# A change to a kernel

A Trainium2 kernel in raw Bass. Each change is traced through the code before it is run; then its result is given, and at the end why.

## The inputs

From the reference program:

~~~python
kernel_name = 'mk_adaln_ffn_d2_seqx_r8_23f270'
~~~

The reference program's inputs, by name, type and shape:

~~~text
x: float32 [2, 512, 128]
cond_1024: float32 [2, 128]
mask_Bx1x1xS_ff0: float32 [2, 1, 1, 512]
L0_cond_c_attn_w: float32 [128, 384]
L0_cond_c_attn_b: float32 [384]
L0_cond_c_proj_w: float32 [128, 128]
L0_cond_c_proj_b: float32 [128]
L0_cond_uk_w: float32 [128, 128]
L0_cond_uk_b: float32 [128]
L0_cond_uv_w: float32 [128, 128]
L0_cond_uv_b: float32 [128]
L0_ffn_expert_tokens: float32 [8, 128]
L0_ffn_W1: float32 [8, 128, 512]
L0_ffn_b1: float32 [8, 512]
L0_ffn_W2: float32 [8, 512, 512]
L0_ffn_b2: float32 [8, 512]
L0_ffn_W3: float32 [8, 512, 128]
L0_ffn_b3: float32 [8, 128]
L1_cond_weight: float32 [1, 128, 128, 1]
L1_ffn_gate_w: float32 [128, 8]
L1_ffn_c_fc: float32 [8, 128, 512]
L1_ffn_fc_bias: float32 [8, 1, 512]
L1_ffn_c_proj: float32 [8, 512, 128]
L1_ffn_proj_bias: float32 [8, 1, 128]
~~~

## The kernel

This version passes the check below. Parts that the changes do not touch are left out, as marked.

~~~python
from contextlib import ExitStack
import concourse.bass as bass
from concourse import mybir
ALU = mybir.AluOpType
ACT = mybir.ActivationFunctionType
F32 = mybir.dt.float32
BF16 = mybir.dt.bfloat16
F16 = mybir.dt.float16
I32 = mybir.dt.int32
U32 = mybir.dt.uint32
AX_X = mybir.AxisListType.X
P = 128
B, S, D = 2, 512, 128
R = S // P
H, HD = 16, 8
G = 4
NG = H // G
KC = S // P
E = 8
HID = 512
HC = HID // P
SM_SCALE = float(HD) ** -0.5
MASKED = -30000.0
Q_PART = (0, 0, 1, 1, 0, 2)
K_PART = (0, 1, 0, 1, 2, 0)
PROD_ROWS = len(Q_PART) * HD
MASK_ROW = PROD_ROWS
MAX_ROW = MASK_ROW + 3
ROWS = MAX_ROW + 3
IMG = 32
SLOTS0 = B * S
NB = (2 * B * S + E * (P - 1)) // P
CAP = int(1.25 * B * S * 2 / E)
CT = -(-CAP // P)
LAST = CAP - (CT - 1) * P
ZERO_COLS = 2048
IN_UP = 16.0
W_UP = 128.0
DOWN = 1.0 / (IN_UP * W_UP)
PRODUCTS = ((0, 0), (0, 1), (1, 0))
W_TILES = HC * HC + 2 * HC
W_RING = 4
LEAD = 3
PAIRS = (NB - LEAD - 4) // 2
REST = LEAD + 2 * PAIRS
DUMP1 = E * CAP
ROW_B1, ROW_B2, ROW_FC, ROW_QKV, ROW_PROJ, ROW_UK, ROW_UV, ROW_ET, ROW_IMG = (
    0, E * HC, 2 * E * HC, 3 * E * HC, 3 * E * HC + 3, 3 * E * HC + 4, 3 * E * HC + 5,
    3 * E * HC + 6, 3 * E * HC + 6 + E)
N_ROWS = ROW_IMG + B
def score_units():
    out = []
    for kc in range(KC):
        heads = 1 if kc < 2 else kc if kc == 2 else 4
        out += [(kc, heads, j) for j in range(0, G, heads)]
    return out
UNITS = score_units()
NU = len(UNITS)
P_RING = 8
LAG = 2
def build(nc, x, cond, mask, attn_w, attn_b, proj_w, proj_b, uk_w, uk_b, uv_w, uv_b,
          et, W1, b1, W2, b2, W3, b3, l1w, gate_w, c_fc, fc_b, c_proj, pr_b, out):
    ctx = ExitStack()
    with ctx:
        def dram(name, shape, dt):
            return nc.dram_tensor(name, shape, dt).ap()
        def sem(name):
            return ctx.enter_context(nc.semaphore(name))
# ... lines 69 to 72 left out
        x1_d = dram("x1_slots", (DUMP1 + P, D), F32)
        y1_d = dram("y1_slots", (DUMP1 + P, D), F32)
        def sb(name, shape, dt=F32, stack=ctx):
            return stack.enter_context(nc.sbuf_tensor(name, shape, dt))
        w2_sb = [[[sb(f"w2_sb{k}{m}{q}", [P, E * P], F16) for q in range(2)] for m in range(HC)]
                 for k in range(HC)]
        w_ring = [sb(f"w_ring{n}", [P, E, P]) for n in range(W_RING)]
        x_sb = sb("x_sb", [P, B, R, D])
        a_sb = sb("a_sb", [P, B, R, D])
        a16_sb = sb("a16_sb", [P, B, R, 2, D], F16)
        ident = sb("ident", [P, P])
        identh = sb("identh", [P, P], F16)
        identb = sb("identb", [P, P], BF16)
# ... lines 86 to 125 left out
        with ExitStack() as at:
            with ExitStack() as pre:
                early = sb("early", [P, 4, H, 32], F32, pre)
                hsel, place, onec, vplace = (early[:, n] for n in range(4))
                k32 = sb("k32", [P, B, IMG + S], F32, pre)
                xT = sb("xT", [P, B, S], F32, pre)
                q32 = sb("q32", [P, B, S], F32, pre)
                part = sb("part", [P, 2, 3, IMG + S], BF16, pre)
                wqkv = sb("wqkv", [P, 3 * D], F32, pre)
                zeros = sb("zeros", [P, ZERO_COLS], F32, pre)[:, :]
                res = sb("res", [P, 2, IMG + S], F32, pre)
                lw_sb, sq_sb, uk_sb, uv_sb, ukT, uvT = (
                    sb(n, [P, P], F32, pre)[:, :] for n in ("lw", "sq", "uk", "uv", "ukT", "uvT"))
            p_ring = sb("p_ring", [P, P_RING, S], F32, at)
            o_sb = sb("o_sb", [P, B * NG, S], F32, at)
            qb = sb("qb", [ROWS, 2, G, S], BF16, at)
            kb = sb("kb", [ROWS, 2, G, IMG + S], BF16, at)
            onT = sb("onT", [P, B, R, P], F32, at)
            aT = sb("aT", [P, B, R, P], F32, at)
            rows_sb = sb("rows_sb", [P, D], F32, at)
            vb_bc = sb("vb_bc", [P, D], F32, at)
            proj_sb = sb("proj_sb", [P, D], F32, at)
            cond_bc = sb("cond_bc", [P, B, D], F32, at)
            nrm = sb("nrm", [P, B, 8], F32, at)
            mask_sb = sb("mask_sb", [B, S], F32, at)
            mres = sb("mres", [B, S], F32, at)
            mpart = sb("mpart", [B, 3, S], BF16, at)
            mrowone = sb("mrowone", [H, 3, IMG + S], BF16, at)
            mrowzero = sb("mrowzero", [H, 3, IMG], BF16, at)
            causal_a = sb("causal_a", [P, P], BF16, at)
            causal_b = sb("causal_b", [P, P], BF16, at)
            hmask = sb("hmask", [P, H], F32, at)
            v_sb = sb("v_sb", [P, B, KC, H, HD + 1], F32, at)
            vimg = sb("vimg", [P, B], F32, at)
            kimg_bd = sb("kimg_bd", [P, B, H], F32, at)
            vimg_bd = sb("vimg_bd", [P, B, H, 32], F32, at)
            simg = sb("simg", [P, B, KC, H], F32, at)
            pimg = sb("pimg", [P, 2, S], F32, at)
            mA = sb("mA", [P, B, KC, H], F32, at)
            negm = sb("negm", [P, KC, G], F32, at)
            mr = sb("mr", [P, KC, G], F32, at)
            mp = sb("mp", [P, KC, 3, G], BF16, at)
            mrow = sb("mrow", [3 * G, 2, S], BF16, at)
            qa = sb("qa", [MAX_ROW, 2, G, S], BF16, at)
            ka = sb("ka", [MAX_ROW, 2, G, IMG + S], BF16, at)
            rden = sb("rden", [P, H], F32, at)
            on_sb = sb("on_sb", [P, 2, H, HD], F32, at)
        w1_sb = [[sb(f"w1_sb{m}{q}", [P, E * P], F16) for q in range(2)] for m in range(HC)]
        w3_sb = [[sb(f"w3_sb{k}{q}", [P, E * P], F16) for q in range(2)] for k in range(HC)]
        b3_sb = sb("b3_sb", [P, E * D])
        fc_sb = sb("fc_sb", [P, E, HID])
        cp_sb = sb("cp_sb", [P, E, HC, D])
        prb_sb = sb("prb_sb", [P, E, D])
        back = sb("back", [P, B, R, 2, D])
# ... lines 180 to 187 left out
        tg = sb("tg", [P, 2, CT, D])
        tgT = sb("tgT", [P, 2, CAP])
        hT = sb("hT", [P, 2, HC, CAP])
        z_sb = sb("z_sb", [P, 2, CT, D])
        def sems(names):
            return [sem(n) for n in names.split()]
        (x_in, rows_in, wqkv_in, uk_in, cond_in, mask_in, misc_in, b3_in, w_up, w_hi, w_lo, l1w_in,
         zero_out, const_out) = sems(
            "x_in rows_in wqkv_in uk_in cond_in mask_in misc_in b3_in w_up w_hi w_lo l1w_in "
            "zero_out const_out")
        w_in = [sem(f"w_in{n}") for n in range(W_RING)]
        pool_step, dve_step, act_step, consts, zeroed = sems("pool_step dve_step act_step consts zeroed")
        (xT_done, xT_ready, cols_done, cols_ready, img_done, img_ready, qkv_done, qkv_ready, hi_ready,
         mid_ready, parts_ready, v_done, v_ready, simg_done, simg_ready, vimg_done, vimg_ready,
         var_ready, sqrt_ready, wc_ready, wcT_done, wcT_ready, mask_ready, kbd_ready, vplace_ready) = sems(
# ... lines 203 to 205 left out
        rows_out = [sem(f"rows_out{n}") for n in range(2 * B)]
        krest_out = [sem(f"krest_out{b}") for b in range(B)]
        a_done, a_used, m_parts, s_done, exp_done, pv_done, o_ready, cnt_ready, slot_ready, tab_ready, row0_ready = sems(
            "a_done a_used m_parts s_done exp_done pv_done o_ready cnt_ready slot_ready tab_ready row0_ready")
# ... lines 210 to 228 left out
        def stepper(eng, stepped):
            steps = 0
            def step(ins):
                nonlocal steps
                steps += 1
                ins.then_inc(stepped, 1)
                eng.wait_ge(stepped, steps)
            return step
        groups = B * NG
        def a_pieces(n):
            out = [("score", n, t, hp) for t in range(KC) for hp in range(G // 2)] if n < groups else []
            if 1 <= n <= groups:
                out.insert(2, ("maxT", n - 1))
            return out
        def s_pieces(n):
            return [("s", n, k) for k in range(NU + 1)]
        def chunk_units(kc):
            return [k + 1 for k, u in enumerate(UNITS) if u[0] == kc]
        def b_pieces():
            out = [[] for _ in range(groups + 1)]
            for c in range(groups * KC + 1):
                n, kc = divmod(c, KC)
                if c < groups * KC:
                    units = ([0] if kc == 0 else []) + chunk_units(kc)
                    out[n] += [("s", n, k) for k in units]
                if c:
                    out[n] += [("pv", *divmod(c - 1, KC))]
            out[groups - 1] += out.pop()
            return out
        def tail(b):
            out = [("on", b, 0), ("on", b, 1), ("onT", b, 0), ("on", b, 2), ("onT", b, 1), ("on", b, 3),
                   ("onT", b, 2), ("onT", b, 3)]
            return out + [("aT", b), ("route", b), ("a", b), ("count", b)]
        def merged(one, two):
            at = sorted([((i + 0.5) / len(one), 0, p) for i, p in enumerate(one)]
                        + [((i + 0.5) / len(two), 1, p) for i, p in enumerate(two)], key=lambda q: q[:2])
            return [p for _, _, p in at]
        by_group = b_pieces()
        schedule = []
        for n in range(groups + LAG):
            first = a_pieces(n) if n < groups + 1 else []
            if n == groups + LAG - 1:
                first = first + tail(0)
            schedule += merged(first, by_group[n - LAG] if n >= LAG else [])
        schedule += tail(1) + [("total",)]
        a_order = [p for p in schedule if p[0] not in ("s", "pv")]
        a_at = {p: i for i, p in enumerate(a_order)}
        pair = [ctx.enter_context(nc.psum_tensor(f"pair{n}", [P, 2, 512], F32)) for n in range(2)]
        single = [ctx.enter_context(nc.psum_tensor(f"bank{n}", [P, 512], F32)) for n in range(4, 8)]
        def bank(n):
            return pair[n // 2][:, n % 2, :] if n < 4 else single[n - 4][:, :]
        def a_bank(piece):
            return pair[a_at[piece] % 2]
        def s_index(n, k):
            return n * (NU + 1) + k
        def p_index(n, k):
            return n * NU + k - 1
        def chunk_of(w):
            n, k = divmod(w, NU)
            return n * KC + UNITS[k][0]
        def block_of(j, c):
            return 2 * j + c, c % 2, j + c // 2
        def later(count, least):
            return not isinstance(count, int) or count >= least
        def table(eng, row, first, n):
            _, values = nc.values_load_multi_w_load_instructions(
                tab[0:1, row, bass.ds(first, n)], engines=[eng], min_val=0,
                max_val=(E - 1) if row == 0 else E * SLOTS0 - P,
                skip_runtime_bounds_check_because="the table's values are clamped when it is made")
            return values
        w2_tiles = [(k, m) for k in range(HC) for m in range(HC)]
        def w_tile(n):
            cols_of = lambda c: slice(c * P, (c + 1) * P)
            if n < HC * HC:
                k, m = w2_tiles[n]
                return W2[:, cols_of(k), cols_of(m)], w2_sb[k][m]
            if n < HC * HC + HC:
                return W1[:, :, cols_of(n - HC * HC)], w1_sb[n - HC * HC]
            k = n - HC * HC - HC
            return W3[:, cols_of(k), :], w3_sb[k]
        width = ZERO_COLS // D
# ... lines 310 to 312 left out
        def _(sp):
            sp.dma_start(x_sb[:, :, :, :], x.rearrange("b (p r) d -> p b r d", r=R)).then_inc(x_in, 16)
            for at_row, n, src in (
                    (ROW_B1, E * HC, b1.rearrange("e (c p) -> (e c) p", p=P)),
# ... lines 317 to 323 left out
                    (ROW_IMG, B, cond)):
                sp.dma_start(rows_sb[at_row:at_row + n, :], src).then_inc(rows_in, 16)
            def store_parts(b):
                for i in range(2):
                    n = 2 * b + i
                    sp.wait_ge(parts_ready, n + 1)
                    rows, which = (k_rows_d[b], K_PART) if i else (q_rows_d[b], Q_PART)
                    width = IMG + S if i else S
                    for c, m in enumerate(which):
                        sp.dma_start(rows[c * HD:(c + 1) * HD].rearrange("d h t -> h d t"),
                                     part[:, i, m, 0:width]).then_inc(rows_out[n], 16)
            sp.wait_ge(consts, 1)
            for b in range(B):
                sp.dma_start(q_rows_d[b][MASK_ROW:MAX_ROW].rearrange("r h t -> h r t"),
                             mrowone[:, :, IMG:]).then_inc(krest_out[b], 16)
                sp.dma_start(k_rows_d[b][MAX_ROW:ROWS].rearrange("r h t -> h r t"),
                             mrowone[:, :, :]).then_inc(krest_out[b], 16)
                sp.dma_start(k_rows_d[b][MASK_ROW:MAX_ROW, :, 0:IMG].rearrange("r h t -> h r t"),
                             mrowzero[:, :, :]).then_inc(krest_out[b], 16)
            sp.wait_ge(mask_ready, 1)
            for b in range(B):
# ... lines 345 to 348 left out
            def rows_stored(b):
                sp.wait_ge(rows_out[2 * b], 16 * len(Q_PART))
                sp.wait_ge(rows_out[2 * b + 1], 16 * len(K_PART))
                sp.wait_ge(krest_out[b], 16 * 6)
            def load_a(n):
                b, g = divmod(n, NG)
                if n >= 2:
                    sp.wait_ge(a_done, a_at[("score", n - 2, KC - 1, G // 2 - 1)] + 1)
                sp.dma_start(qa[:, n % 2], q_rows_d[b][:, g * G:(g + 1) * G, :]).then_inc(qka_in[n % 2], 16)
                sp.dma_start(ka[:, n % 2], k_rows_d[b][0:MAX_ROW, g * G:(g + 1) * G, :]
                             ).then_inc(qka_in[n % 2], 16)
            def load_b(n):
                b, g = divmod(n, NG)
                if n >= 2:
                    sp.wait_ge(s_done, s_index(n - 1, 0))
                sp.dma_start(qb[0:MAX_ROW, n % 2], q_rows_d[b][:, g * G:(g + 1) * G, :]
                             ).then_inc(qkb_in[n % 2], 16)
                sp.dma_start(kb[:, n % 2], k_rows_d[b][:, g * G:(g + 1) * G, :]).then_inc(qkb_in[n % 2], 16)
                sp.wait_ge(a_used, a_at[("maxT", n)] + 1)
                for m in range(3):
                    sp.dma_start(qb[MAX_ROW + m:MAX_ROW + m + 1, n % 2], mrow[m * G:(m + 1) * G, n % 2, :]
                                 ).then_inc(qkb_in[n % 2], 16)
# ... lines 371 to 383 left out
            def load_block(j, c, first):
                i, s, _ = block_of(j, c)
                if later(i, 2):
                    sp.wait_ge(tx_done, i - 1)
                sp.dma_start(xg[:, s].rearrange("p q d -> p (q d)"), x0_d[bass.ds(first, P), :]
                             ).then_inc(xg_in[s], 16)
            def store_block(j, c):
                i, s, _ = block_of(j, c)
                sp.wait_ge(y_ready, i + 1)
                sp.dma_start(y0_d[bass.ds(i * P, P), :], y_sb[:, s, :]).then_inc(y_out[s], 16)
# ... lines 394 to 412 left out
            def load_expert(e):
                if e >= 2:
                    sp.wait_ge(tt_done, e - 1)
                whole = e * CAP + (CT - 1) * P
                sp.dma_start(tg[:, e % 2, 0:CT - 1], x1_d[e * CAP:whole, :]
                             .rearrange("(c p) d -> p c d", p=P)).then_inc(tg_in[e % 2], 16)
                sp.dma_start(tg[0:LAST, e % 2, CT - 1], x1_d[whole:whole + LAST, :]
                             ).then_inc(tg_in[e % 2], 16)
            def store_expert(e):
                sp.wait_ge(z_ready, e + 1)
                whole = e * CAP + (CT - 1) * P
                sp.dma_start(y1_d[e * CAP:whole, :].rearrange("(c p) d -> p c d", p=P),
                             z_sb[:, e % 2, 0:CT - 1, :]).then_inc(z_out[e % 2], 16)
                sp.dma_start(y1_d[whole:whole + LAST, :], z_sb[0:LAST, e % 2, CT - 1, :]
                             ).then_inc(z_out[e % 2], 16)
# ... lines 428 to 439 left out
        def _(pool):
# ... lines 441 to 479 left out
            for n in range(E * SLOTS0 // P // width):
                pool.dma_start(x0_clear[n], zeros.bitcast(F16)).then_inc(zero_out, 16)
            x1_clear = x1_d[0:DUMP1].rearrange("(p w) d -> p (w d)", p=P)
            half = DUMP1 // P * D // 2
# ... lines 484 to 487 left out
            def load_weights(n):
                if n >= W_RING:
                    pool.wait_ge(w_lo, n - W_RING + 1)
                pool.dma_start(w_ring[n % W_RING][:, :, :], w_tile(n)[0].rearrange("e p n -> p e n")
                               ).then_inc(w_in[n % W_RING], 16)
            def low_part(n):
                pool.wait_ge(w_hi, n + 1)
                _, (hi, lo) = w_tile(n)
                pool.tensor_tensor(lo[:, :], w_ring[n % W_RING][:, :, :].rearrange("p e n -> p (e n)"),
                                   hi[:, :], ALU.subtract).then_inc(w_lo, 1)
                if n + W_RING < W_TILES:
                    load_weights(n + W_RING)
            for n in range(W_RING):
                load_weights(n)
            for n in range(HC * HC):
                low_part(n)
            def parts16(b, r):
                return a16_sb[:, b, r].rearrange("p q d -> p (q d)")
            def dispatch(b, rows, slots, dst, signal):
                for r in range(R):
                    for k in range(2):
                        pool.indirect_dma_start(
                            dst, bass.IndirectOffsetOnAxis(ap=slots[:, k, b, r:r + 1], axis=0),
                            rows(b, r), None).then_inc(signal, 16)
            pool.wait_ge(slot_ready, 1)
            dispatch(0, parts16, slot0, x0_d, sent0)
            for n in range(HC * HC, W_TILES):
                low_part(n)
            pool.dma_start(b3_sb[:, :], b3.rearrange("e d -> (e d)").partition_broadcast(P)
                           ).then_inc(b3_in, 16)
            pool.wait_ge(slot_ready, 2)
            dispatch(1, parts16, slot0, x0_d, sent0)
            pool.wait_ge(a_used, len(a_order))
            pool.dma_start(fc_sb[:, :, :], c_fc.rearrange("e p n -> p e n")).then_inc(l1w_in, 16)
            pool.dma_start(cp_sb[:, :, :, :], c_proj.rearrange("e (c p) n -> p e c n", p=P)
                           ).then_inc(l1w_in, 16)
            pool.dma_start(prb_sb[:, :, :].rearrange("p e d -> p (e d)"),
                           pr_b.rearrange("e o d -> (e o d)").partition_broadcast(P)).then_inc(l1w_in, 16)
            def collect(slots, src, signals):
                for b in range(B):
                    for r in range(R):
                        for k in range(2):
                            pool.indirect_dma_start(
                                back[:, b, r, k, :], None, src,
                                bass.IndirectOffsetOnAxis(ap=slots[:, k, b, r:r + 1], axis=0)
                            ).then_inc(signals[b * R + r], 16)
# ... lines 534 to 544 left out
        def _(act):
            act.dma_start(wqkv[:, :], attn_w).then_inc(wqkv_in, 16)
            act.dma_start(uk_sb, uk_w).then_inc(uk_in, 16)
            act.dma_start(uv_sb, uv_w).then_inc(uk_in, 16)
            act.dma_start(vb_bc[:, :], attn_b[2 * D:3 * D].partition_broadcast(P)).then_inc(misc_in, 16)
            act.dma_start(lw_sb, l1w.rearrange("a o i c -> (a o) (i c)")).then_inc(cond_in, 16)
            for b in range(B):
                act.dma_start(cond_bc[:, b, :], cond[b].partition_broadcast(P)).then_inc(cond_in, 16)
            act.dma_start(mask_sb[:, :], mask.rearrange("b i j s -> (b i j) s")).then_inc(mask_in, 16)
            act.dma_start(proj_sb[:, :], proj_w).then_inc(misc_in, 16)
            act.dma_start(projb_bc[:, :], proj_b.partition_broadcast(P)).then_inc(misc_in, 16)
            act.dma_start(gate_sb[:, :], gate_w).then_inc(misc_in, 16)
            act.wait_ge(var_ready, 1)
            act.activation(nrm[:, :, 2], nrm[:, :, 1], ACT.Sqrt).then_inc(sqrt_ready, 1)
            for n in range(2 * B):
                b, i = divmod(n, 2)
                w = IMG + S if i else S
                src = k32[:, b, :] if i else q32[:, b, :]
                act.wait_ge(qkv_ready, n + 1)
                if n >= 2:
                    act.wait_ge(rows_out[n - 2], 16 * len(Q_PART))
                act.copy(part[:, i, 0, 0:w], src).then_inc(hi_ready, 1)
                act.wait_ge(mid_ready, n + 1)
                act.copy(part[:, i, 1, 0:w], res[:, i, 0:w]).then_inc(act_step, 1)
            def high_part(n):
                act.wait_ge(w_in[n % W_RING], 16 * (n // W_RING + 1))
                tile = w_ring[n % W_RING][:, :, :].rearrange("p e n -> p (e n)")
                act.activation(tile, tile, ACT.Copy, scale=W_UP).then_inc(w_up, 1)
                act.wait_ge(w_up, n + 1)
                act.copy(w_tile(n)[1][0][:, :], tile).then_inc(w_hi, 1)
            act.wait_ge(zero_out, 16 * n_clear)
            act.wait_ge(parts_ready, 2 * B)
            for piece in schedule:
                if piece[0] != "s":
                    continue
                _, n, k = piece
                v = s_index(n, k)
                if v % 4 == 1 and v // 4 < HC * HC:
                    high_part(v // 4)
                act.wait_ge(s_done, v + 1)
                if k == 0:
                    if n >= 2:
                        act.wait_ge(pv_done, (n - 2) * KC + 1)
                    act.activation(pimg[:, n % 2, :], bank(4 + v % 3), ACT.Exp).then_inc(exp_done, 1)
                    continue
                w = p_index(n, k)
                if w >= P_RING:
                    act.wait_ge(pv_done, chunk_of(w - P_RING) + 1)
                kc, heads, _ = UNITS[k - 1]
                width = heads * (S - kc * P)
                act.activation(p_ring[:, w % P_RING, 0:width], bank(4 + v % 3)[:, 0:width], ACT.Exp
                               ).then_inc(exp_done, 1)
            act.wait_ge(pv_done, groups * KC)
            for n in range(HC * HC, HC * HC + HC):
                high_part(n)
            act.wait_ge(a_done, a_at[("on", B - 1, R - 1)] + 1)
            for n in range(HC * HC + HC, W_TILES):
                high_part(n)
            def hidden_units(i, e, got, to, bias_row, done):
                for c in range(HC):
                    ins = act.activation(to[:, c * P:(c + 1) * P], got[:, c * P:(c + 1) * P], ACT.Gelu,
                                         bias=cols[:, bass.ds(e * HC + (bias_row + c), 1)], scale=DOWN)
                ins.then_inc(done, 1)
            def gelu1(j, c, e):
                i, s, _ = block_of(j, c)
                act.wait_ge(mm1_done, i + 1)
                if later(i, 1):
                    act.wait_ge(h1_ready, i)
                hidden_units(i, e, bank(1 + s), h32[:, 0], ROW_B1, gelu1_done)
            def gelu2(j, c, e):
                i, s, _ = block_of(j, c)
                act.wait_ge(mm2_done, i + 1)
                if later(i, 1):
                    act.wait_ge(h2_ready, i)
                hidden_units(i, e, bank(3 + s), h32[:, 1], ROW_B2, gelu2_done)
            act.wait_ge(tab_ready, 1)
            act.wait_ge(a_used, len(a_order))
            of = table(mybir.EngineType.Activation, 0, 0, LEAD + 1)
            gelu1(0, 0, of[0])
# ... lines 624 to 647 left out
        def _(pe):
# ... lines 649 to 701 left out
            def score(n, t, hp):
                b, g = divmod(n, NG)
                pe.wait_ge(qka_in[n % 2], 32 * (n // 2 + 1))
                n_keys = (t + 1) * P
                for i in range(2):
                    j = 2 * hp + i
                    to = a_bank(("score", n, t, hp))[:, i, :]
                    mm(to[:, 0:n_keys], qa[:, n % 2, j, t * P:(t + 1) * P],
                       ka[:, n % 2, j, IMG:IMG + n_keys], start=True, stop=False)
                    ins = mm(to[:, t * P:n_keys], identb[:, :], causal_a[:, :], start=False, stop=True)
                return ins
# ... lines 713 to 750 left out
            for piece in schedule:
# ... lines 752 to 758 left out
                if a_at[piece] >= 2:
                    pe.wait_ge(a_used, a_at[piece] - 1)
                to = a_bank(piece)[:, 0, :]
                if kind == "score":
# ... lines 763 to 767 left out
                        ins = tr(to[0:3 * G, t * P:(t + 1) * P], mp[:, t, :, :].rearrange("p m h -> p (m h)"),
                                 identb[:, :])
                elif kind == "on":
                    b, r = arg
                    pe.wait_ge(o_ready, (b + 1) * NG)
                    for g in range(NG):
                        ins = tr(to[:, g * P:(g + 1) * P], o_sb[:, b * NG + g, r::R], ident[:, :])
                elif kind == "onT":
                    b, r = arg
                    pe.wait_ge(a_used, a_at[("on", b, r)] + 1)
                    ins = tr(to[:, 0:P], on_sb[:, r % 2].rearrange("p h d -> p (h d)"), ident[:, :])
                elif kind == "aT":
                    b, = arg
                    pe.wait_ge(misc_in, 64)
                    pe.wait_ge(a_used, a_at[("onT", b, R - 1)] + 1)
                    ins = mm(to, proj_sb[:, :], onT[:, b].rearrange("p r q -> p (r q)"), start=True, stop=True)
                elif kind == "a":
# ... lines 785 to 788 left out
                elif kind == "route":
                    b, = arg
                    pe.wait_ge(a_used, a_at[("aT", b)] + 1)
                    for r in range(R):
                        ins = mm(to[:, r * E:(r + 1) * E], aT[:, b, r, :], cols[:, ROW_ET:ROW_ET + E],
# ... lines 794 to 804 left out
            def transpose_x(j, c):
                i, s, turn = block_of(j, c)
                pe.wait_ge(xg_in[s], 16 * (turn + 1))
                if later(i, 1):
                    pe.wait_ge(xgT_ready, i)
                to = bank(0).bitcast(F16)
                for q in range(2):
                    ins = tr(to[:, q * P:(q + 1) * P], xg[:, s, q, :], identh[:, :])
                ins.then_inc(tx_done, 1)
            def first_layer(j, c, e):
                i, s, _ = block_of(j, c)
                pe.wait_ge(xgT_ready, i + 1)
                if later(i, 2):
                    pe.wait_ge(gelu1_done, i - 1)
                for m in range(HC):
                    for n, (wq, xq) in enumerate(PRODUCTS):
                        ins = mm(bank(1 + s)[:, m * P:(m + 1) * P], w1_sb[m][wq][:, bass.ds(e * P, P)],
                                 xgT[:, s, xq, :], start=(n == 0), stop=(n == len(PRODUCTS) - 1))
                ins.then_inc(mm1_done, 1)
            def second_layer(j, c, e):
                i, s, _ = block_of(j, c)
                pe.wait_ge(h1_ready, i + 1)
                if later(i, 2):
                    pe.wait_ge(gelu2_done, i - 1)
                for m in range(HC):
                    for k in range(HC):
                        for n, (wq, hq) in enumerate(PRODUCTS):
                            ins = mm(bank(3 + s)[:, m * P:(m + 1) * P], w2_sb[k][m][wq][:, bass.ds(e * P, P)],
                                     h1[:, s, hq, k * P:(k + 1) * P], start=(k == 0 and n == 0),
                                     stop=(k == HC - 1 and n == len(PRODUCTS) - 1))
                ins.then_inc(mm2_done, 1)
            def third_layer(j, c, e):
                i, s, _ = block_of(j, c)
                pe.wait_ge(h2_ready, i + 1)
                if later(i, 1):
                    pe.wait_ge(y_ready, i)
                for k in range(HC):
                    for n, (wq, hq) in enumerate(PRODUCTS):
                        ins = mm(bank(5)[:, 0:D], h2[:, s, hq, k * P:(k + 1) * P],
                                 w3_sb[k][wq][:, bass.ds(e * P, P)], start=(k == 0 and n == 0),
                                 stop=(k == HC - 1 and n == len(PRODUCTS) - 1))
                ins.then_inc(mm3_done, 1)
            pe.wait_ge(tab_ready, 1)
            pe.wait_ge(a_used, len(a_order))
            pe.wait_ge(w_lo, W_TILES - HC)
            of = table(mybir.EngineType.PE, 0, 0, LEAD + 1)
            transpose_x(0, 0)
            transpose_x(0, 1)
            first_layer(0, 0, of[0])
            for i in range(LEAD):
                transpose_x(0, i + 2)
                first_layer(0, i + 1, of[i + 1])
                second_layer(0, i, of[i])
                if i == 0:
                    pe.wait_ge(w_lo, W_TILES)
                if i:
                    third_layer(0, i - 1, of[i - 1])
            with pe.Fori(0, PAIRS) as j:
                of = table(mybir.EngineType.PE, 0, 2 * j + (LEAD - 1), 4)
                for n in range(2):
                    transpose_x(j, LEAD + n + 2)
# ... lines 866 to 900 left out
            def transpose_t(e):
                pe.wait_ge(tg_in[e % 2], 32 * (e // 2 + 1))
                if e >= 2:
                    pe.wait_ge(tgT_ready, e - 1)
                for c in range(CT):
                    k = P if c < CT - 1 else LAST
                    ins = tr(bank(e % 2)[:, c * P:c * P + k], tg[0:k, e % 2, c, :], ident[0:k, 0:k])
                ins.then_inc(tt_done, 1)
            def hidden(e):
                pe.wait_ge(tgT_ready, e + 1)
                for c in range(HC):
                    n = e * HC + c
                    if n >= 2:
                        pe.wait_ge(hT_ready, n - 1)
                    mm(bank(2 + c % 2)[:, 0:CAP], fc_sb[:, e, c * P:(c + 1) * P], tgT[:, e % 2, :],
                       start=True, stop=True).then_inc(fc_done, 1)
            def project(e):
                pe.wait_ge(hT_ready, (e + 1) * HC)
                if e >= 2:
                    pe.wait_ge(z_ready, e - 1)
                for t in range(CT):
                    k = P if t < CT - 1 else LAST
                    for c in range(HC):
                        ins = mm(bank(4 + e % 2)[0:k, t * P:t * P + D], hT[:, e % 2, c, t * P:t * P + k],
                                 cp_sb[:, e, c, :], start=(c == 0), stop=(c == HC - 1))
                ins.then_inc(z_done, 1)
# ... lines 927 to 937 left out
        def _(dve):
# ... lines 939 to 961 left out
            copy(ukT, bank(2)[:, P:2 * P])
            copy(uvT, bank(2)[:, 2 * P:3 * P]).then_inc(cols_ready, 1)
            dve.wait_ge(cols_ready, 1)
            def qkv(n):
                b, i = divmod(n, 2)
                dve.wait_ge(qkv_done, n + 1)
                if i == 0:
                    ts(q32[:, b, :], bank(4 + n), cols[:, ROW_QKV:ROW_QKV + 1], SM_SCALE, ALU.add, ALU.mult
                       ).then_inc(qkv_ready, 1)
                else:
                    ts(k32[:, b, IMG:], bank(4 + n), cols[:, ROW_QKV + 1:ROW_QKV + 2], None, ALU.add
                       ).then_inc(qkv_ready, 1)
            def residue(n):
                b, i = divmod(n, 2)
                w = IMG + S if i else S
                src = k32[:, b, :] if i else q32[:, b, :]
                dve.wait_ge(hi_ready, n + 1)
                tt(res[:, i, 0:w], src, part[:, i, 0, 0:w], ALU.subtract).then_inc(mid_ready, 1)
            def last_part(n):
                b, i = divmod(n, 2)
                w = IMG + S if i else S
                dve.wait_ge(act_step, n + 1)
                tt(part[:, i, 2, 0:w], res[:, i, 0:w], part[:, i, 1, 0:w], ALU.subtract
                   ).then_inc(parts_ready, 1)
            qkv(0)
            dve.wait_ge(img_done, 1)
            dve.memset(k32[:, :, 0:IMG], 0.0)
            step(ts(vimg[:, :], bank(3)[:, B:2 * B], cols[:, ROW_UV:ROW_UV + 1], None, ALU.add))
            step(ts(k32[:, :, 0], bank(3)[:, 0:B], cols[:, ROW_UK:ROW_UK + 1], None, ALU.add))
# ... lines 991 to 1033 left out
            def maxima(n):
                b, g = divmod(n, NG)
                mine = slice(g * G, (g + 1) * G)
                dve.wait_ge(a_used, a_at[("score", n, KC - 1, G // 2 - 1)] + 1)
                if n:
                    dve.wait_ge(a_done, a_at[("maxT", n - 1)] + 1)
                step(tt(mr[:, :, :], mA[:, b, :, mine], simg[:, b, :, mine], ALU.max))
                step(ts(negm[:, :, :], mr[:, :, :], -1.0, None, ALU.mult))
                step(copy(mp[:, :, 0, :], negm[:, :, :]))
                step(tt(mr[:, :, :], negm[:, :, :], mp[:, :, 0, :], ALU.subtract))
                step(copy(mp[:, :, 1, :], mr[:, :, :]))
                tt(mp[:, :, 2, :], mr[:, :, :], mp[:, :, 1, :], ALU.subtract).then_inc(m_parts, 1)
            def choose(b):
                for r in range(R):
                    ins = dve.max(top_v[:, b, r, :], lg[:, b, r, :])
                step(ins)
                for r in range(R):
                    ins = dve.max_index(top_i[:, b, r, :], top_v[:, b, r, :], lg[:, b, r, :])
                step(ins)
                step(copy(top_f[:, b, :, 0:2], top_i[:, b, :, 0:2]))
                for k in range(2):
                    ins = tt(oh[:, k, b], iota_e[:, :, :], top_f[:, b, :, k:k + 1].broadcast_to([P, R, E]),
                             ALU.is_equal)
                step(ins)
            for piece in schedule:
                kind, *arg = piece
                if kind == "s":
                    continue
                if kind == "pv":
                    n, kc = arg
                    if kc == KC - 1:
                        dve.wait_ge(pv_done, (n + 1) * KC)
                        copy(o_sb[:, n, :], bank(7)).then_inc(o_ready, 1)
                    continue
                dve.wait_ge(a_done, a_at[piece] + 1)
                got = a_bank(piece)
                flat = got[:, 0, :]
                if kind == "score":
                    n, t, hp = arg
# ... lines 1073 to 1077 left out
                elif kind == "maxT":
                    n, = arg
                    if n >= 2:
                        dve.wait_ge(qkb_in[n % 2], 80 * (n // 2))
                    copy(mrow[:, n % 2, :], flat.bitcast(BF16)[0:3 * G, 0:S]).then_inc(a_used, 1)
                elif kind == "on":
                    b, r = arg
                    view = flat.rearrange("p (h c) -> p h c", c=32)
                    dve.wait_ge(a_used, a_at[piece])
                    step(dve.reciprocal(rden[:, :], view[:, :, HD]))
                    tt(on_sb[:, r % 2], view[:, :, 0:HD],
# ... lines 1089 to 1164 left out
            def copy_x(j, c):
                i, s, _ = block_of(j, c)
                dve.wait_ge(tx_done, i + 1)
                if later(i, 2):
                    dve.wait_ge(mm1_done, i - 1)
                copy(xgT[:, s].rearrange("p q n -> p (q n)"), bank(0).bitcast(F16)[:, 0:2 * P]
                     ).then_inc(xgT_ready, 1)
            def split_1(j, c):
                i, s, _ = block_of(j, c)
                dve.wait_ge(gelu1_done, i + 1)
                if later(i, 2):
                    dve.wait_ge(mm2_done, i - 1)
                ts(h1[:, s, 0, :], h32[:, 0], IN_UP, None, ALU.mult).then_inc(hi1_ready, 1)
                dve.wait_ge(hi1_ready, i + 1)
                dve.scalar_tensor_tensor(out=h1[:, s, 1, :], in0=h32[:, 0], scalar=IN_UP, in1=h1[:, s, 0, :],
                                         op0=ALU.mult, op1=ALU.subtract).then_inc(h1_ready, 1)
            def split_2(j, c):
                i, s, _ = block_of(j, c)
                dve.wait_ge(gelu2_done, i + 1)
                if later(i, 2):
                    dve.wait_ge(mm3_done, i - 1)
                ts(h2[:, s, 0, :], h32[:, 1], IN_UP, None, ALU.mult).then_inc(hi2_ready, 1)
                dve.wait_ge(hi2_ready, i + 1)
                dve.scalar_tensor_tensor(out=h2[:, s, 1, :], in0=h32[:, 1], scalar=IN_UP, in1=h2[:, s, 0, :],
                                         op0=ALU.mult, op1=ALU.subtract).then_inc(h2_ready, 1)
            def result(j, c, e):
                i, s, turn = block_of(j, c)
                dve.wait_ge(mm3_done, i + 1)
                if later(i, 2):
                    dve.wait_ge(y_out[s], 16 * turn)
                dve.scalar_tensor_tensor(out=y_sb[:, s, :], in0=bank(5)[:, 0:D], scalar=DOWN,
                                         in1=b3_sb[:, bass.ds(e * D, D)], op0=ALU.mult, op1=ALU.add
                                         ).then_inc(y_ready, 1)
            dve.wait_ge(tab_ready, 1)
            dve.wait_ge(b3_in, 16)
            of = table(mybir.EngineType.DVE, 0, 0, LEAD)
            copy_x(0, 0)
            copy_x(0, 1)
            split_1(0, 0)
            for i in range(LEAD):
# ... lines 1205 to 1272 left out
            def copy_t(e):
                dve.wait_ge(tt_done, e + 1)
                if e >= 2:
                    dve.wait_ge(fc_done, (e - 1) * HC)
                copy(tgT[:, e % 2, :], bank(e % 2)[:, 0:CAP]).then_inc(tgT_ready, 1)
            def add_bias(e):
                dve.wait_ge(z_done, e + 1)
                if e >= 2:
                    dve.wait_ge(z_out[e % 2], 32 * (e // 2))
                got = bank(4 + e % 2)
                tt(z_sb[:, e % 2, 0:CT - 1, :], got[:, 0:(CT - 1) * D].rearrange("p (c d) -> p c d", d=D),
                   prb_sb[:, e:e + 1, :].broadcast_to([P, CT - 1, D]), ALU.add)
                tt(z_sb[0:LAST, e % 2, CT - 1, :], got[0:LAST, (CT - 1) * D:CT * D], prb_sb[0:LAST, e, :],
                   ALU.add).then_inc(z_ready, 1)
# ... lines 1287 to 1302 left out
_INS = ['x', 'cond_1024', 'mask_Bx1x1xS_ff0', 'L0_cond_c_attn_w', 'L0_cond_c_attn_b', 'L0_cond_c_proj_w',
# ... lines 1304 to 1307 left out
_OUTS = [((B, S, D), 'float32')]
def kernel(**inputs):
# ... lines 1310 to 1315 left out
    for name in _INS:
        a = _np.ascontiguousarray(inputs[name])
        arrays[f"in_{name}_dram"] = a
        args.append(nc.dram_tensor(f"in_{name}_dram", a.shape, _mybir.dt.from_np(a.dtype), kind="ExternalInput").ap())
    for i, (shape, dtype) in enumerate(_OUTS):
        dt = _mybir.dt.from_np(_np.dtype(dtype))
        args.append(nc.dram_tensor(f"out_{i}_dram", shape, dt, kind="ExternalOutput").ap())
# ... lines 1323 to 1326 left out
~~~

## The check

Each version is built for the chip and then run in the instruction-level simulator with its race detector on. The run must end, and the outputs must be finite and agree with the reference within bounds. A version can fail by a data race, a semaphore race, a deadlock, NaN or inf, wrong values, a read of memory that it has not written, or a refusal by the build. The simulator fills memory that was never written with NaN and refuses most reads of bytes that still belong to an earlier tile.

## Change 1, to the kernel above

~~~diff
--- before.py
+++ after.py
@@ -39,6 +39,7 @@
 DOWN = 1.0 / (IN_UP * W_UP)
 PRODUCTS = ((0, 0), (0, 1), (1, 0))
 W_TILES = HC * HC + 2 * HC
+W_EARLY = HC * HC + HC
 W_RING = 4
 LEAD = 3
 PAIRS = (NB - LEAD - 4) // 2
@@ -57,6 +58,7 @@
 UNITS = score_units()
 NU = len(UNITS)
 P_RING = 8
+O_RING = 6
 LAG = 2
 def build(nc, x, cond, mask, attn_w, attn_b, proj_w, proj_b, uk_w, uk_b, uv_w, uv_b,
           et, W1, b1, W2, b2, W3, b3, l1w, gate_w, c_fc, fc_b, c_proj, pr_b, out):
@@ -76,6 +78,7 @@
             return stack.enter_context(nc.sbuf_tensor(name, shape, dt))
         w2_sb = [[[sb(f"w2_sb{k}{m}{q}", [P, E * P], F16) for q in range(2)] for m in range(HC)]
                  for k in range(HC)]
+        w1_sb = [[sb(f"w1_sb{m}{q}", [P, E * P], F16) for q in range(2)] for m in range(HC)]
         w_ring = [sb(f"w_ring{n}", [P, E, P]) for n in range(W_RING)]
         x_sb = sb("x_sb", [P, B, R, D])
         a_sb = sb("a_sb", [P, B, R, D])
@@ -130,28 +133,34 @@
                 k32 = sb("k32", [P, B, IMG + S], F32, pre)
                 xT = sb("xT", [P, B, S], F32, pre)
                 q32 = sb("q32", [P, B, S], F32, pre)
-                part = sb("part", [P, 2, 3, IMG + S], BF16, pre)
+                part = sb("part", [P, 2 * B, 3, IMG + S], BF16, pre)
                 wqkv = sb("wqkv", [P, 3 * D], F32, pre)
+                mask_sb = sb("mask_sb", [B, S], F32, pre)
+                mres = sb("mres", [B, S], F32, pre)
+                mpart = sb("mpart", [B, 3, S], BF16, pre)
+                mrowone = sb("mrowone", [H, 3, IMG + S], BF16, pre)
+                mrowzero = sb("mrowzero", [H, 3, IMG], BF16, pre)
+                vb_bc = sb("vb_bc", [P, D], F32, pre)
+                cond_bc = sb("cond_bc", [P, B, D], F32, pre)
                 zeros = sb("zeros", [P, ZERO_COLS], F32, pre)[:, :]
                 res = sb("res", [P, 2, IMG + S], F32, pre)
                 lw_sb, sq_sb, uk_sb, uv_sb, ukT, uvT = (
                     sb(n, [P, P], F32, pre)[:, :] for n in ("lw", "sq", "uk", "uv", "ukT", "uvT"))
             p_ring = sb("p_ring", [P, P_RING, S], F32, at)
-            o_sb = sb("o_sb", [P, B * NG, S], F32, at)
+            o_sb = sb("o_sb", [P, O_RING, S], F32, at)
             qb = sb("qb", [ROWS, 2, G, S], BF16, at)
             kb = sb("kb", [ROWS, 2, G, IMG + S], BF16, at)
             onT = sb("onT", [P, B, R, P], F32, at)
             aT = sb("aT", [P, B, R, P], F32, at)
+            pimg = sb("pimg", [P, 2, S], F32, at)
+            mrow = sb("mrow", [3 * G, 2, S], BF16, at)
+            on_sb = sb("on_sb", [P, 2, H, HD], F32, at)
+            mA = sb("mA", [P, B, KC, H], F32, at)
+            qa = sb("qa", [MAX_ROW, 2, G, S], BF16, at)
+            ka = sb("ka", [MAX_ROW, 2, G, IMG + S], BF16, at)
             rows_sb = sb("rows_sb", [P, D], F32, at)
-            vb_bc = sb("vb_bc", [P, D], F32, at)
             proj_sb = sb("proj_sb", [P, D], F32, at)
-            cond_bc = sb("cond_bc", [P, B, D], F32, at)
             nrm = sb("nrm", [P, B, 8], F32, at)
-            mask_sb = sb("mask_sb", [B, S], F32, at)
-            mres = sb("mres", [B, S], F32, at)
-            mpart = sb("mpart", [B, 3, S], BF16, at)
-            mrowone = sb("mrowone", [H, 3, IMG + S], BF16, at)
-            mrowzero = sb("mrowzero", [H, 3, IMG], BF16, at)
             causal_a = sb("causal_a", [P, P], BF16, at)
             causal_b = sb("causal_b", [P, P], BF16, at)
             hmask = sb("hmask", [P, H], F32, at)
@@ -160,17 +169,10 @@
             kimg_bd = sb("kimg_bd", [P, B, H], F32, at)
             vimg_bd = sb("vimg_bd", [P, B, H, 32], F32, at)
             simg = sb("simg", [P, B, KC, H], F32, at)
-            pimg = sb("pimg", [P, 2, S], F32, at)
-            mA = sb("mA", [P, B, KC, H], F32, at)
             negm = sb("negm", [P, KC, G], F32, at)
             mr = sb("mr", [P, KC, G], F32, at)
             mp = sb("mp", [P, KC, 3, G], BF16, at)
-            mrow = sb("mrow", [3 * G, 2, S], BF16, at)
-            qa = sb("qa", [MAX_ROW, 2, G, S], BF16, at)
-            ka = sb("ka", [MAX_ROW, 2, G, IMG + S], BF16, at)
             rden = sb("rden", [P, H], F32, at)
-            on_sb = sb("on_sb", [P, 2, H, HD], F32, at)
-        w1_sb = [[sb(f"w1_sb{m}{q}", [P, E * P], F16) for q in range(2)] for m in range(HC)]
         w3_sb = [[sb(f"w3_sb{k}{q}", [P, E * P], F16) for q in range(2)] for k in range(HC)]
         b3_sb = sb("b3_sb", [P, E * D])
         fc_sb = sb("fc_sb", [P, E, HID])
@@ -191,9 +193,9 @@
         z_sb = sb("z_sb", [P, 2, CT, D])
         def sems(names):
             return [sem(n) for n in names.split()]
-        (x_in, rows_in, wqkv_in, uk_in, cond_in, mask_in, misc_in, b3_in, w_up, w_hi, w_lo, l1w_in,
+        (x_in, rows_in, wqkv_in, uk_in, cond_in, mask_in, misc_in, b3_in, w_up, w_hi, w_lo, w3_lo, l1w_in,
          zero_out, const_out) = sems(
-            "x_in rows_in wqkv_in uk_in cond_in mask_in misc_in b3_in w_up w_hi w_lo l1w_in "
+            "x_in rows_in wqkv_in uk_in cond_in mask_in misc_in b3_in w_up w_hi w_lo w3_lo l1w_in "
             "zero_out const_out")
         w_in = [sem(f"w_in{n}") for n in range(W_RING)]
         pool_step, dve_step, act_step, consts, zeroed = sems("pool_step dve_step act_step consts zeroed")
@@ -267,7 +269,7 @@
         schedule = []
         for n in range(groups + LAG):
             first = a_pieces(n) if n < groups + 1 else []
-            if n == groups + LAG - 1:
+            if n == groups - 1:
                 first = first + tail(0)
             schedule += merged(first, by_group[n - LAG] if n >= LAG else [])
         schedule += tail(1) + [("total",)]
@@ -331,7 +333,7 @@
                     width = IMG + S if i else S
                     for c, m in enumerate(which):
                         sp.dma_start(rows[c * HD:(c + 1) * HD].rearrange("d h t -> h d t"),
-                                     part[:, i, m, 0:width]).then_inc(rows_out[n], 16)
+                                     part[:, n, m, 0:width]).then_inc(rows_out[n], 16)
             sp.wait_ge(consts, 1)
             for b in range(B):
                 sp.dma_start(q_rows_d[b][MASK_ROW:MAX_ROW].rearrange("r h t -> h r t"),
@@ -499,7 +501,7 @@
                     load_weights(n + W_RING)
             for n in range(W_RING):
                 load_weights(n)
-            for n in range(HC * HC):
+            for n in range(W_EARLY):
                 low_part(n)
             def parts16(b, r):
                 return a16_sb[:, b, r].rearrange("p q d -> p (q d)")
@@ -511,8 +513,6 @@
                             rows(b, r), None).then_inc(signal, 16)
             pool.wait_ge(slot_ready, 1)
             dispatch(0, parts16, slot0, x0_d, sent0)
-            for n in range(HC * HC, W_TILES):
-                low_part(n)
             pool.dma_start(b3_sb[:, :], b3.rearrange("e d -> (e d)").partition_broadcast(P)
                            ).then_inc(b3_in, 16)
             pool.wait_ge(slot_ready, 2)
@@ -561,11 +561,9 @@
                 w = IMG + S if i else S
                 src = k32[:, b, :] if i else q32[:, b, :]
                 act.wait_ge(qkv_ready, n + 1)
-                if n >= 2:
-                    act.wait_ge(rows_out[n - 2], 16 * len(Q_PART))
-                act.copy(part[:, i, 0, 0:w], src).then_inc(hi_ready, 1)
+                act.copy(part[:, n, 0, 0:w], src).then_inc(hi_ready, 1)
                 act.wait_ge(mid_ready, n + 1)
-                act.copy(part[:, i, 1, 0:w], res[:, i, 0:w]).then_inc(act_step, 1)
+                act.copy(part[:, n, 1, 0:w], res[:, i, 0:w]).then_inc(act_step, 1)
             def high_part(n):
                 act.wait_ge(w_in[n % W_RING], 16 * (n // W_RING + 1))
                 tile = w_ring[n % W_RING][:, :, :].rearrange("p e n -> p (e n)")
@@ -579,7 +577,7 @@
                     continue
                 _, n, k = piece
                 v = s_index(n, k)
-                if v % 4 == 1 and v // 4 < HC * HC:
+                if v % 4 == 1 and v // 4 < W_EARLY:
                     high_part(v // 4)
                 act.wait_ge(s_done, v + 1)
                 if k == 0:
@@ -595,11 +593,11 @@
                 act.activation(p_ring[:, w % P_RING, 0:width], bank(4 + v % 3)[:, 0:width], ACT.Exp
                                ).then_inc(exp_done, 1)
             act.wait_ge(pv_done, groups * KC)
-            for n in range(HC * HC, HC * HC + HC):
-                high_part(n)
             act.wait_ge(a_done, a_at[("on", B - 1, R - 1)] + 1)
-            for n in range(HC * HC + HC, W_TILES):
-                high_part(n)
+            for n in range(W_EARLY, W_TILES):
+                act.wait_ge(w_in[n % W_RING], 16 * (n // W_RING + 1))
+                tile = w_ring[n % W_RING][:, :, :].rearrange("p e n -> p (e n)")
+                act.activation(w_tile(n)[1][0][:, :], tile, ACT.Copy, scale=W_UP).then_inc(w_hi, 1)
             def hidden_units(i, e, got, to, bias_row, done):
                 for c in range(HC):
                     ins = act.activation(to[:, c * P:(c + 1) * P], got[:, c * P:(c + 1) * P], ACT.Gelu,
@@ -771,7 +769,7 @@
                     b, r = arg
                     pe.wait_ge(o_ready, (b + 1) * NG)
                     for g in range(NG):
-                        ins = tr(to[:, g * P:(g + 1) * P], o_sb[:, b * NG + g, r::R], ident[:, :])
+                        ins = tr(to[:, g * P:(g + 1) * P], o_sb[:, (b * NG + g) % O_RING, r::R], ident[:, :])
                 elif kind == "onT":
                     b, r = arg
                     pe.wait_ge(a_used, a_at[("on", b, r)] + 1)
@@ -846,7 +844,7 @@
                 ins.then_inc(mm3_done, 1)
             pe.wait_ge(tab_ready, 1)
             pe.wait_ge(a_used, len(a_order))
-            pe.wait_ge(w_lo, W_TILES - HC)
+            pe.wait_ge(w_lo, W_EARLY)
             of = table(mybir.EngineType.PE, 0, 0, LEAD + 1)
             transpose_x(0, 0)
             transpose_x(0, 1)
@@ -856,7 +854,7 @@
                 first_layer(0, i + 1, of[i + 1])
                 second_layer(0, i, of[i])
                 if i == 0:
-                    pe.wait_ge(w_lo, W_TILES)
+                    pe.wait_ge(w3_lo, HC)
                 if i:
                     third_layer(0, i - 1, of[i - 1])
             with pe.Fori(0, PAIRS) as j:
@@ -976,12 +974,12 @@
                 w = IMG + S if i else S
                 src = k32[:, b, :] if i else q32[:, b, :]
                 dve.wait_ge(hi_ready, n + 1)
-                tt(res[:, i, 0:w], src, part[:, i, 0, 0:w], ALU.subtract).then_inc(mid_ready, 1)
+                tt(res[:, i, 0:w], src, part[:, n, 0, 0:w], ALU.subtract).then_inc(mid_ready, 1)
             def last_part(n):
                 b, i = divmod(n, 2)
                 w = IMG + S if i else S
                 dve.wait_ge(act_step, n + 1)
-                tt(part[:, i, 2, 0:w], res[:, i, 0:w], part[:, i, 1, 0:w], ALU.subtract
+                tt(part[:, n, 2, 0:w], res[:, i, 0:w], part[:, n, 1, 0:w], ALU.subtract
                    ).then_inc(parts_ready, 1)
             qkv(0)
             dve.wait_ge(img_done, 1)
@@ -1063,7 +1061,9 @@
                     n, kc = arg
                     if kc == KC - 1:
                         dve.wait_ge(pv_done, (n + 1) * KC)
-                        copy(o_sb[:, n, :], bank(7)).then_inc(o_ready, 1)
+                        if n >= O_RING:
+                            dve.wait_ge(a_done, a_at[("on", (n - O_RING) // NG, R - 1)] + 1)
+                        copy(o_sb[:, n % O_RING, :], bank(7)).then_inc(o_ready, 1)
                     continue
                 dve.wait_ge(a_done, a_at[piece] + 1)
                 got = a_bank(piece)
@@ -1195,6 +1195,12 @@
                 dve.scalar_tensor_tensor(out=y_sb[:, s, :], in0=bank(5)[:, 0:D], scalar=DOWN,
                                          in1=b3_sb[:, bass.ds(e * D, D)], op0=ALU.mult, op1=ALU.add
                                          ).then_inc(y_ready, 1)
+            for n in range(W_EARLY, W_TILES):
+                dve.wait_ge(w_hi, n + 1)
+                _, (hi, lo) = w_tile(n)
+                dve.scalar_tensor_tensor(out=lo[:, :], in0=w_ring[n % W_RING][:, :, :].rearrange(
+                    "p e n -> p (e n)"), scalar=W_UP, in1=hi[:, :], op0=ALU.mult, op1=ALU.subtract
+                    ).then_inc(w3_lo, 1)
             dve.wait_ge(tab_ready, 1)
             dve.wait_ge(b3_in, 16)
             of = table(mybir.EngineType.DVE, 0, 0, LEAD)
~~~

### Trace

1. The diff, in order.
- New constants: `W_EARLY = HC * HC + HC` = 20 and `O_RING = 6`.
- `w1_sb` is allocated before `w_ring`, outside the `at` scope.
- `part` grows to 2*B slots. `mask_sb`, `mres`, `mpart`, `mrowone`, `mrowzero`, `vb_bc`, `cond_bc` move into `pre`.
- `o_sb` shrinks from 8 to 6 slots. `pimg`, `mrow`, `on_sb`, `mA`, `qa`, `ka` move up within `at`.
- The semaphore `w3_lo` is new.
- `tail(0)` moves from schedule round 9 to round 7.
- SP, ACT and DVE index `part` by `n`, and ACT's wait on `rows_out[n - 2]` goes.
- Pool does 20 `low_part` calls before dispatch 0; the later loop is removed.
- ACT does high parts 0..19 inside the schedule, and the last four in one instruction each.
- PE reads `o_sb` modulo 6, waits `w_lo` 20 and then `w3_lo` 4.
- DVE waits before it reuses an `o_sb` slot, and makes the four W3 low parts.

2. Do the constants fit the unit counts? `UNITS` has 4+4+2+1 = 11 entries, so NU+1 = 12 and v runs 0..95. `v % 4 == 1 and v // 4 < W_EARLY` fires at v = 1, 5, ..., 77, twenty times, the last in group 6 at k = 5. All twenty high parts are issued.

3. Does the weight ring feed tiles 20..23? `low_part(16)` through `low_part(19)` issue loads 20..23, since n + 4 < 24. `load_weights(23)` waits `w_lo` 20, met by Pool's twentieth increment. ACT waits `w_in[...]` at 16*6 = 96, six loads per slot. Ring slots 0..3 then stay unscaled in place.

4. Are the new W3 values right? ACT writes fp16 of 128*w into `hi`; DVE computes `w*W_UP - hi`, fp32 and fp16 SBUF inputs to an fp16 output. DVE waits `w_hi` 21..24. PE waits `w3_lo` at HC = 4 before `third_layer(0, 0)`. Both halves are written before use.

5. Can the moved tail deadlock? `("on", 0, r)` waits `o_ready` 4. `pv(3, 3)` is the first pv of `by_group[4]`, in round 6, before round 7. Round 8 contributes `maxT(7)`, round 9 no A pieces. The printed waits of the tail point backwards.

6. Does the six-slot ring hold? Copy n = 6 goes to slot 0 and waits `a_done` past `("on", 0, 3)`, issued in round 7; `pv(6, 3)` is in `by_group[7]`, round 9. Copy n = 7 goes to slot 1. Batch 1 reads slots 4, 5, 0, 1. Writers and readers of `o_sb` among themselves are ordered.

7. What overlaps between `pre` and `at`? From the region base: `part` is 20736..33792, the mask and row buffers 35328..45952, `zeros` 47488..55680, `res` 55680..60032, `uvT` ends at 63104. In `at`: `p_ring` 0..16384, `o_sb` 16384..28672, `qb` 28672..36864, `kb` 36864..45568, `onT` to 49664, `aT` to 53760, `pimg` to 57856, `mrow` to 59904, `on_sb` to 60928, `mA` to 61440, `qa` to 69632.
`pimg` over `zeros` is closed by ACT's `act.wait_ge(zero_out, 16 * n_clear)`. `qa` over `ukT` and `uvT` follows `rows_out[1]`, whose image column follows `img_done`, provided `rows_stored(0)` precedes it. `qb` slot 0 (28672..32768) lies on the batch 1 parts, 27264..33792. Whether `rows_stored(1)` precedes `load_b(0)` is in left-out lines, so this stays undecided.

8. What overlaps between `at` and the buffers allocated after it closes? Now `w3_sb` is first: 8 tiles of 1024 fp16 = 16384 bytes, 0..16384. `b3_sb` is 1024 fp32 = 4096 bytes, 16384..20480. `o_sb` slot 0 is 16384..18432 and slot 1 is 18432..20480. So `b3_sb` covers exactly `o_sb` slots 0 and 1.
Before the change `w1_sb` and `w3_sb` took 0..32768 and `b3_sb` took 32768..36864, over the first `qb` slot.

9. When does Pool write `b3_sb`? The printed order is now `for n in range(W_EARLY): low_part(n)`, `pool.wait_ge(slot_ready, 1)`, `dispatch(0, ...)`, then `pool.dma_start(b3_sb[:, :], ...)`. The strongest printed conditions are `w_hi` 20, reached around group 6 unit 5, and `slot_ready` 1. The increment of `slot_ready` is left out; its threshold of 1 gates dispatch of batch 0, and 2 that of batch 1.
The removed `for n in range(HC * HC, W_TILES): low_part(n)` carried waits on `w_hi` 17..24. ACT issued those high parts after `act.wait_ge(pv_done, groups * KC)`, and the last four after the final `on`. With that loop gone, the DMA no longer waits for the end of attention.

10. Who still uses those bytes? DVE runs `copy(o_sb[:, n % O_RING, :], bank(7))` for n = 6 and 7 into slots 0 and 1 in rounds 9 and later. PE reads both slots in `("on", 1, r)`, after round 9. Does any line order these against Pool's DMA? `dve.wait_ge(b3_in, 16)` comes only after the whole schedule. DVE's wait before the copy is on `a_done` for `("on", 0, 3)`, which says nothing about the bias DMA. Pool has no wait on `pv_done`, `o_ready` or `a_done` before it. `slot_ready` 2 is waited on only after the DMA is issued.
The DMA write and the DVE write to the same 4096 bytes per partition are therefore unordered. Its write is also unordered with PE's batch 1 reads. The Trainium skill's DMA page gives a completion semaphore as the ordering available, and none is waited on here.

11. Remaining late writes. ACT's W3 `hi` writes, over `p_ring`, follow `pv_done` 32 and the last `on`. The DVE `lo` writes follow those through `w_hi`. `fc_sb`, `cp_sb` and `prb_sb` follow `pool.wait_ge(a_used, len(a_order))`. Only `b3_sb` lost its order.

12. Weighing. The `part` against `qb` question is open in unseen lines. The `b3_sb` overlap follows from printed sizes, scopes and waits and depends on no timing for its lack of order. Wrong biases or wrong attention rows could result, but the race detector should report the unordered pair first. The forecast is a data race between the bias DMA and the `o_sb` accesses of groups 6 and 7.

Verdict before the run: it fails with a data race (chance of passing: 7 in 100).

### Result

The version failed with a data race.

~~~text
RaceCondition: Single-core race (core 0)
WRITE(o_sb) without proper synchronization with prior op WRITE(b3_sb) that updates b3_in to 16, but this WRITE only waited on b3_in >= 0. The prior op is SDMA packets on SWDGE queue 0 (qPoolDynamic) engines 0,1,2,3,4,5,6,7,8,9,10,11,12,13,14,15 (#40 on engine 0).
Prior Instruction I-537 :  PL DMACopy out=[dt.float32@b3_sb_set:[[1024, 128], [1, 1024]]] in=[dt.float32@in_L0_ffn_b3_dram_set:[[0, 128], [1, 1024]]] queue=qPoolDynamic mode=Copy oob_is_err=True cce_op=AluOpType.bypass single_packet=False ant_dge_precooked=False  update:S[b3_in]+=16
Current Instruction I-5372 : DVE TensorCopy wait:S[a_done]>=77 out=[dt.float32@o_sb_set:[[3072, 128], [1, 512]]] in=[dt.float32@bank7_set:[[512, 128], [1, 512]]]  update:S[o_ready]++1
~~~

## Trying a fix

Steps 8 to 10 found this: I-537 is Pool's `b3_sb` load, I-5372 the copy of group 6 into `o_sb` slot 0; `a_done` >= 77 covers only `("on", 0, 3)`. The load must follow the batch 1 reads; the printed `a_used` wait supplies that.

~~~diff
--- before.py
+++ after.py
@@ -514,9 +514,9 @@
             pool.wait_ge(slot_ready, 1)
             dispatch(0, parts16, slot0, x0_d, sent0)
-            pool.dma_start(b3_sb[:, :], b3.rearrange("e d -> (e d)").partition_broadcast(P)
-                           ).then_inc(b3_in, 16)
             pool.wait_ge(slot_ready, 2)
             dispatch(1, parts16, slot0, x0_d, sent0)
             pool.wait_ge(a_used, len(a_order))
+            pool.dma_start(b3_sb[:, :], b3.rearrange("e d -> (e d)").partition_broadcast(P)
+                           ).then_inc(b3_in, 16)
             pool.dma_start(fc_sb[:, :, :], c_fc.rearrange("e p n -> p e n")).then_inc(l1w_in, 16)
             pool.dma_start(cp_sb[:, :, :, :], c_proj.rearrange("e (c p) n -> p e c n", p=P)
~~~

The full `a_used` count follows DVE's copies and PE's reads for `("on", 1, r)`, so both uses of slots 0 and 1 precede the load. DVE waits on `b3_in` only after its schedule, so no cycle appears, and no count or byte total changes. The remaining risk is a later race among buffers shifted down by 16384 bytes, some in left-out lines; the printed late writes all have their waits, so a pass is likely. Chance of passing: 83 in 100.

The patched version passed the check.

The run confirms that the load placed after the full `a_used` count passes; it was not run on a chip. The patch cures the fault; the full `a_used` count covers every A piece, which is more than the last `on` reads need. In the cause, "covers only" is too narrow: that count covers A pieces 0 through 76, ending with `("on", 0, 3)`. The shifted buffers of the forecast raised no second fault.

## Why change 1 failed

The Trainium skill's DMA page gives the rule: DMA engines do not wait on semaphores, so a wait that holds a transfer back must stand on the issuing sequencer before it. After the change Pool had no printed wait there for the last use of `o_sb` slots 0 and 1. A wait on `b3_in` ahead of the copies would order the writes, but the copies would then overwrite the biases. Before the change `b3_sb` lay at 32768..36864, on `qb` slot 0, and the removed `low_part` loop protected it. On a chip, copies that land after the load overwrite all 4096 bias bytes; a load between copy and read loses attention output.

The trace in hindsight. Steps 8 to 10 decided it: the byte overlap, the waits lost with the removed loop, and the missing order against the DVE copy.

Step 10 is false in "in rounds 9 and later": `range(groups + LAG)` is 0..9, and both copies fall in round 9, the last.

Step 7 left `part` against `qb` open on unseen lines. The patched version keeps that layout and passed, so the simulator found no fault there. Step 9 left the increment of `slot_ready` unread; the patched load does not rest on it.

To carry over. When a change shrinks or reorders buffers in a scope whose bytes are reused, or removes waits from the queue that writes a later buffer, recompute which old buffer each later one covers. Then check that the waits left ahead of that write still follow the old buffer's last use.
